# A change to a kernel

A Trainium2 kernel in raw Bass. Each change is traced through the code before it is run; then its result is given, and at the end why.

## The inputs

From the reference program:

~~~python
kernel_name = 'mk_sandwich_d1_jaxref_r8_d37a5f'
~~~

The reference program's inputs, by name, type and shape:

~~~text
L0_attn_x: float32 [1, 2048, 128]
L0_attn_Wq: float32 [128, 128]
L0_attn_bq: float32 [128]
L0_attn_Wk: float32 [128, 128]
L0_attn_bk: float32 [128]
L0_attn_Wv: float32 [128, 128]
L0_attn_bv: float32 [128]
L0_attn_Wo: float32 [128, 128]
L0_attn_bo: float32 [128]
L0_ffn_Wqkv: float32 [6, 128, 3072]
L0_ffn_q_scale: float32 [6, 64]
L0_ffn_k_scale: float32 [6, 64]
L0_ffn_Wo: float32 [6, 1024, 128]
L0_ffn_ln_g: float32 [6, 128]
L0_ffn_ln_b: float32 [6, 128]
L0_ffn_W1: float32 [6, 128, 682]
L0_ffn_b1: float32 [6, 682]
L0_ffn_W2: float32 [6, 341, 128]
L0_ffn_b2: float32 [6, 128]
~~~

## The kernel

This version passes the check below. Parts that the changes do not touch are left out, as marked.

~~~python
from contextlib import ExitStack
import numpy as np
import concourse.bass as bass
from concourse import mybir
F32 = mybir.dt.float32
BF16 = mybir.dt.bfloat16
ALU = mybir.AluOpType
ACT = mybir.ActivationFunctionType
AX = mybir.AxisListType
P = 128
T, C = 2048, 128
NT = T // P
EPS = 1e-5
H1, D1 = 16, 8
HG, NHG = 4, 4
NPAIR = 9
ROWS = NPAIR * D1
QC = 512
NQC = T // QC
SCALE1 = 1.0 / float(np.sqrt(np.float32(D1)))
L, H, DH, W = 6, 16, 64, 32
INNER = H * DH
FF = int(C * 4 * 2 / 3)
WPT = P // W
NTILE = L * NT
PHASES = 4
QK_SCALE = 8.0
NEG = -3.0e38
def constants():
    half = np.arange(0, DH, 2, dtype=np.float64)
    freq = 1.0 / 10000.0 ** (half / DH)
    base = (half + 0.4 * DH) / (1.4 * DH)
    p = np.arange(P)[:, None, None] + P * np.arange(PHASES)[:, None] - P * PHASES // 2
    ang = np.concatenate([p * freq, p * freq], -1)
    grow = base ** (p / (W // 2))
# ... lines 36 to 50 left out
    a = np.arange(W)
    now = np.where(a[None, :] > a[:, None], NEG, 0)
    before = np.where(a[None, :] < a[:, None], NEG, 0)
    pattern = np.zeros((P, 2 * W))
    pattern[:W] = np.concatenate([before, now], 1)
# ... lines 56 to 58 left out
    for m in range(P):
        row = m % W + (0 if m // W % 2 else W)
        select[row, :, m] = 1
    for m in range(W):
        select[W + m, 0, m], select[2 * W + m, 0, m] = 0, 1
    r = np.arange(P)
    tri_q = np.where(r[None, :] > r[:, None], NEG, 0)
    tri_k = np.zeros((P, QC))
    tri_k[:, :QC - P] = NEG
    tri_k[:, QC - P:] = np.where(r[:, None] > r[None, :], NEG, 0)
    f = lambda x: np.ascontiguousarray(x, dtype=np.float32)
    b = lambda x: np.ascontiguousarray((f(x).view(np.uint32) >> 16).astype(np.uint16))
    return {
        "c_rot": f(rot), "c_back": f(back), "c_centre": f(centre), "c_pattern": b(pattern),
        "c_select": b(select), "c_tri_q": b(tri_q), "c_tri_k": b(tri_k),
# ... lines 74 to 76 left out
LEAD = 70
CLOSE = 26
CHUNKS = ((0, 1), (1, 2), (2, 4))
def items_of(unit):
    pieces = [("max", unit, h, t, c) for t in range(4 * unit, 4 * unit + 4) for h in range(HG) for c in range(1 + (t >= NT // 2))]
    return pieces + [("turn", unit)]
def schedule():
    steps = [(qc, kt) for qc in range(NQC) for kt in range(QC // P * (qc + 1))]
# ... lines 85 to 90 left out
    def busy(engine, start, cost):
        clock[engine] = max(clock[engine], start) + cost
        return clock[engine]
    while score < HG * len(every) or part < len(items) or pv < len(every) or pending:
        can = []
        if score < HG * len(every):
            k, qc, kt = every[score // HG]
            if (k, qc) in unit_end:
                at = max(unit_end[k, qc], exp_end[score - 3] if score >= 3 else 0)
                can.append((max(at, clock["pe"]), 0 if clock["act"] < clock["pe"] + 60 else 3, "score"))
        if pv < len(every) and HG * (pv + 1) <= score and not (every[pv][2] == 0 and pending):
            at = exp_end[HG * (pv + 1) - 1]
            if every[pv][2] == 0 and pv:
                at = max(at, pv_end[-1] + 250)
            can.append((max(at, clock["pe"]), 1 if pv + 2 <= score // HG else 2, "pv"))
        if pending:
            can.append((max(pending[0][0], clock["pe"]), 0, "out"))
        if part < len(items) and items[part][0] in stack_end:
            k, kind, unit, *i = items[part]
            at = max(stack_end[k], part_end[part - 2] if part >= 2 else 0)
            if kind == "turn":
                at = max(at, part_end[part - 1] + 50)
            late = maxed < scored + HG * LEAD
            can.append((max(at, clock["pe"]), (0 if late else 2) if clock["dve"] < clock["pe"] + 100 else 4, "part"))
        begin, _, what = min(can, key=lambda c: (max(c[0], clock["pe"] + 8), c[1], c[2]))
        if what == "score":
# ... lines 117 to 120 left out
            if s >= 2:
                end = max(end, pv_end[s - 2] if len(pv_end) > s - 2 else 0)
            exp_end.append(busy("act", end + 15, 10 + 13 * width))
            order.append((k, "score", s % len(steps), score % HG))
# ... lines 125 to 135 left out
        elif what == "out":
            _, k, qc = pending.pop(0)
            busy("dve", busy("pe", begin, 55) + 10, 90)
            order.append((k, "out", qc))
        else:
            k, kind, unit, *i = items[part]
            if kind == "max":
                width = min(8, i[1] + 1 - 8 * i[2])
                part_end.append(busy("dve", busy("pe", begin, 6 * width + 8) + 10, 18 + 13 * width))
                maxed += width
            else:
                part_end.append(busy("dve", busy("pe", begin, 20) + 10, 130))
                unit_end[k, unit] = part_end[-1] + 500
            order.append(items[part])
            part += 1
    after = [(CLOSE, "yT", 0)]
# ... lines 152 to 155 left out
    for s, what, c in sorted(after, key=lambda i: (i[0], i[1] != "xT", i[2])):
        at = next((n for n, i in enumerate(order) if i == (NHG - 1, "score", s, 0)), len(order) - 1)
        order.insert(at, (NHG - 1, what, c))
    order += [(NHG - 1, what, NQC - 1) for what in ("yT", "z", "xT")]
    return steps, order
def build(nc, a, out):
    steps, order = schedule()
    NS = len(steps)
    index = {i: n for n, i in enumerate(i for u in range(NQC) for i in items_of(u))}
    NPC = len(index)
    nc.disable_value_cache = True
    with ExitStack() as ctx:
        def sb(name, shape, dt=F32):
            return ctx.enter_context(nc.sbuf_tensor(name, shape, dt))
        def sem(name):
            return ctx.enter_context(nc.semaphore(name))
        bank = ctx.enter_context(nc.psum_tensor("bank", [P, 8, 512], F32))
        qk_parts = nc.dram_tensor("qk_parts", (2, 3, P, T), BF16, kind="Internal").ap()
        max_parts = nc.dram_tensor("max_parts", (NHG * NQC, 3, HG * 4, P), BF16, kind="Internal").ap()
        x = sb("x", [P, NT, C])
        kept = sb("kept", [P, NT, C])
        ident = sb("ident", [P, P])
        identb = sb("identb", [P, P], BF16)
        stat = sb("stat", [P, 6, NT])
# ... lines 180 to 191 left out
        centre = sb("centre", [P, P])
        mean = sb("mean", [P, 1])
        one = sb("one", [P, 1])
        pattern = sb("pattern", [P, 2 * W], BF16)
# ... lines 196 to 199 left out
        def part(*shape, dt=F32):
            size = int(np.prod(shape)) // (2 if dt == BF16 else 1)
            v = arena[:, used[0]:used[0] + size]
            used[0] += size
            assert used[0] <= 30976, used
            if dt != F32:
                v = v.bitcast(dt)
            if len(shape) == 1:
                return v
            names = "abcdef"[:len(shape)]
            return v.rearrange(f"p ({' '.join(names)}) -> p {' '.join(names)}",
                               **{n: d for n, d in zip(names[1:], shape[1:])})
        qst = part(2, HG, T, dt=BF16)
        kst = part(2, HG, T, dt=BF16)
        ring = part(8, QC)
        _ = part(QC, 4)
# ... lines 216 to 247 left out
        part(2)
        qT = part(8, P)
        kT = part(2, 8, W + P)
        vv = part(2, WPT, 8, DH)
        prob = part(8, 2, 2 * W)
        probT = part(8, P)
        att = part(8, 2, DH)
        attT = part(8, P)
# ... lines 256 to 291 left out
        k_passed = sem("k_passed")
        k_proj = sem("k_proj")
        k_rn = sem("k_rn")
        k_rot = sem("k_rot")
# ... lines 296 to 311 left out
        out_done = sem("out_done")
        pT_read = sem("pT_read")
        pT_ready = sem("pT_ready")
        parts_out = [sem(f"parts_out_{b}") for b in range(4)]
# ... lines 316 to 320 left out
        pv_done = sem("pv_done")
        pv_ready = sem("pv_ready")
        qT_read = sem("qT_read")
        qT_ready = sem("qT_ready")
        q_copied = sem("q_copied")
# ... lines 326 to 328 left out
        q_norm = sem("q_norm")
        q_proj = sem("q_proj")
        q_rn = sem("q_rn")
        q_rot = sem("q_rot")
# ... lines 333 to 344 left out
        s_max = sem("s_max")
        s_ready = sem("s_ready")
        s_rsum = sem("s_rsum")
        s_sub = sem("s_sub")
# ... lines 349 to 355 left out
        v_copied = sem("v_copied")
# ... lines 357 to 392 left out
        NCONST = 12
        NSTACK = 19
        block = ctx.enter_context(nc.Block())
        def weights_q(sp, l):
            sp.dma_start(wqk[:, 0:INNER], a["L0_ffn_Wqkv"][l, :, 0:INNER]).then_inc(wq_loaded, 16)
        def weights_k(sp, l):
            sp.dma_start(wqk[:, INNER:2 * INNER], a["L0_ffn_Wqkv"][l, :, INNER:2 * INNER]).then_inc(wk_loaded, 16)
        def weights_qk(sp, l):
            weights_q(sp, l)
            weights_k(sp, l)
        def weights_v(sp, l):
            sp.dma_start(wv[:, :], a["L0_ffn_Wqkv"][l, :, 2 * INNER:3 * INNER]).then_inc(wv_loaded, 16)
        def weights_o(sp, l):
            sp.dma_start(wo[:, :, :], a["L0_ffn_Wo"][l].rearrange("(k p) n -> p k n", p=P)).then_inc(wo_loaded, 16)
        def weights_1(sp, l):
            sp.dma_start(w1[:, :], a["L0_ffn_W1"][l]).then_inc(w1_loaded, 16)
        def weights_2(sp, l):
            sp.dma_start(w2[:, 0:2], a["L0_ffn_W2"][l, 0:2 * P].rearrange("(k p) n -> p k n", p=P)).then_inc(w2_loaded, 16)
            sp.dma_start(w2[0:FF - 2 * P, 2], a["L0_ffn_W2"][l, 2 * P:FF]).then_inc(w2_loaded, 16)
        def biases(sp):
            with nc.allow_non_contiguous_dma(reason="biases by partition, once"):
                for i in range(2):
                    for c in range(3):
                        m = min(P, FF - P * c)
                        src = a["L0_ffn_b1"][:, FF * i + P * c:FF * i + P * c + m].rearrange("l p -> p l")
                        sp.dma_start(b1[0:m, :, i, c], src).then_inc(bias_in, 16)
                sp.dma_start(b2[:, :], a["L0_ffn_b2"].rearrange("l c -> c l")).then_inc(bias_in, 16)
        def wait(eng, what, value):
            if not isinstance(value, int) or value > 0:
                eng.wait_ge(what, value)
        def on(n, lag):
            return not isinstance(n, int) or 0 <= n - lag < NTILE
        def at(t, l, lag):
            return (t - lag) % NT, l - (1 if t < lag else 0)
        def flat(eng, it):
            for n in range(NTILE + 4):
                it(n, n % NT, n // NT)
        def tab(l, t, s, cs):
            return table[:, t % PHASES, bass.ds(l, 1), s, cs, :]
        def turned_back(t):
            return t > 0 and t % PHASES == 0
        def passes(t, l):
            full = NT - NT // PHASES
            return full * l + sum(i % PHASES != 0 for i in range(t))
        def returns(t, l):
            full = NT // PHASES - 1
            return full * l + sum(turned_back(i) for i in range(t))
        def first_query(qc, kt):
            return P * max(0, kt - QC // P * qc) if qc else 0
        def stack(eng, g, slot, sides, lo, hi, done):
            for s in sides:
                dst = kst if s else qst
                for i in range(3):
                    for j in range(3):
                        r = (3 * i + j) * D1
                        part = qk_parts[s, j if s else i].rearrange("(g h d) t -> d g h t", g=NHG, h=HG)
                        eng.dma_start(dst[r:r + D1, bass.ds(slot, 1), :, lo:hi], part[:, bass.ds(g, 1), :, lo:hi]).then_inc(done, 16)
        def clear_maxima(eng, slot, done):
            eng.dma_start(qst[ROWS:ROWS + 3, bass.ds(slot, 1)],
                          a["c_zeros"].rearrange("r (s h t) -> r s h t", s=1, h=HG)).then_inc(done, 16)
        def ones_row(eng, slot, done):
            eng.dma_start(kst[ROWS:ROWS + 3, slot], a["c_ones"].rearrange("r (h t) -> r h t", h=HG)).then_inc(done, 16)
        @block.sync
        def _(sp):
# ... lines 457 to 463 left out
            def parts(b):
                cols = slice(QC * b, QC * b + QC)
                for s, p3 in ((0, parts_q), (1, parts_k)):
                    for i in range(3):
                        sp.wait_ge(parts_ready, 6 * b + 3 * s + i + 1)
                        sp.dma_start(qk_parts[s, i, :, cols], p3[i][:, cols]).then_inc(parts_out[b], 16)
            def maxima(g, slot, u):
                sp.wait_ge(mpart_ready, NQC * g + u + 1)
                unit = max_parts[bass.ds(NQC * g + u, 1)]
                sp.dma_start(unit.rearrange("g i m q -> m (g i) q"), mpart).then_inc(max_out, 16)
                sp.wait_ge(max_out, 16 * (NQC * g + u + 1))
                wait(sp, max_in, 16 * (NQC * g + u))
                sp.dma_start(qst[ROWS:ROWS + 3, bass.ds(slot, 1), :, QC * u:QC * u + QC],
                             unit.rearrange("g i (h t) q -> i g h (t q)", h=HG)).then_inc(max_in, 16)
# ... lines 478 to 495 left out
            def copied(n, m):
                par = n % 2
                wait(sp, v_read, 2 * n + m + 1)
                for odd in range(2):
                    r = DH * odd
                    sp.dma_start(vv[r:r + W, par, 2 * m], vv[r:r + W, par, 2 * m + 1]).then_inc(v_copied, 16)
                    if m == 0:
                        sp.dma_start(vv[r + W:r + 2 * W, par, 2], vv[r + W:r + 2 * W, par, 1]).then_inc(v_copied, 16)
            def passed(n):
                wait(sp, pv_ready, n)
                wait(sp, v_passed, 32 * n)
                for odd in range(2):
                    r = DH * odd + W
                    sp.dma_start(vv[r:r + W, 1 - n % 2, 0], vv[r:r + W, n % 2, 3]).then_inc(v_passed, 16)
            def ends_layer(m):
                return 0 <= m < NTILE and m % NT == NT - 1 and m // NT + 1 < L
            for n in range(NTILE + 3):
                if ends_layer(n):
                    sp.wait_ge(q_proj, n + 1)
                    weights_q(sp, n // NT + 1)
                if 1 <= n <= NTILE:
# ... lines 517 to 527 left out
                if ends_layer(n):
                    sp.wait_ge(k_proj, n + 1)
                    weights_k(sp, n // NT + 1)
                if ends_layer(n - 3):
# ... lines 532 to 540 left out
        def _(gp):
            gp.dma_start(ident[:, :], a["c_ident"]).then_inc(ident_in, 16)
            for dst, n in ((rot[:, :, :], "rot"), (back[:, :], "back"), (centre[:, :], "centre"), (mean[:, :], "mean"),
                           (pattern[:, :], "pattern"), (select[:, :, :], "select"),
                           (trik, "tri_k"), (triq, "tri_q")):
# ... lines 546 to 576 left out
            gp.wait_ge(oT_read, NHG * NQC)
            gp.memset(kT, 0.0).then_inc(tiles_clear, 1)
            gp.memset(vv, 0.0).then_inc(tiles_clear, 1)
            def it(n, t, l):
                def sine(s, copied, rotated, done):
                    gp.wait_ge(copied, n + 1)
                    wait(gp, rotated, n)
                    gp.tensor_tensor(rots[:, s], raw_qk[:, s], tab(l, t, s, 1).to_broadcast([P, H, DH]), ALU.mult).then_inc(done, 1)
# ... lines 585 to 588 left out
                if on(n, 0) and t % PHASES:
                    gp.wait_ge(kT_read, 2 * n)
                    wait(gp, s_ready, n - 1)
                    last = kT[:, 1 - t % 2, :, P:P + W]
                    gp.tensor_tensor(kT[:, t % 2, :, 0:W], last, one[:, :].unsqueeze(2).to_broadcast([P, 8, W]), ALU.mult).then_inc(k_passed, 1)
                if on(n, 0):
                    gp.wait_ge(k_copied, n + 1)
# ... lines 596 to 600 left out
        def _(act):
            def norm_sqrt(i):
                act.wait_ge(sumsq_ready, i + 1)
                act.activation(stat[:, 5, :], stat[:, 4, :], ACT.Sqrt).then_inc(sqrt_ready, 1)
# ... lines 605 to 619 left out
            def exps(k):
                for s, (qc, kt) in enumerate(steps):
                    lo = first_query(qc, kt)
                    for h in range(HG):
                        u = HG * s + h
                        act.wait_ge(score_ready, HG * NS * k + u + 1)
                        if h == 0:
                            act.wait_ge(pv_done, NS * k + (s - 1 if s >= 2 else 0))
                        act.activation(ring[:, u % 8, lo:QC], bank[:, 4 + u % 3, lo:QC], ACT.Exp,
                                       scale=SCALE1).then_inc(exp_done, 1)
# ... lines 630 to 632 left out
            def scale(i):
                c = slice(4 * (i // 2), 4 * (i // 2) + 4)
                act.wait_ge(mean_square, i + 1)
                act.activation(stat[:, 5, c], stat[:, 4, c], ACT.Ln).then_inc(mean_log, 1)
                act.wait_ge(mean_log, i + 1)
                act.activation(stat[:, 2, c], stat[:, 5, c], ACT.Exp, scale=-0.5).then_inc(scale_ready, 1)
# ... lines 639 to 644 left out
            def it(n, t, l):
                def copied(s, projected, sined, squared, done):
                    act.wait_ge(projected, n + 1)
                    wait(act, sined, n)
                    wait(act, squared, n)
                    act.activation(raw_qk[:, s].rearrange("p h d -> p (h d)"),
                                   bank[:, 2 * s:2 * s + 2, :].rearrange("p b n -> p (b n)"), ACT.Copy).then_inc(done, 1)
                def values(k, m):
                    act.wait_ge(v_proj, 2 * k + m + 1)
                    wait(act, pv_ready, k - 1)
                    wait(act, v_copied, 96 * (k - 1))
                    wait(act, v_passed, 32 * (k - 1))
                    act.activation(vv[:, (t + m) % 2, 2 * m + 1], bank[:, 7, :].rearrange("p (k d) -> p k d", k=8),
                                   ACT.Copy).then_inc(v_read, 1)
                def inverse_norm(s, summed, normed, floor, ln, done):
                    act.wait_ge(summed, n + 1)
                    act.activation(floored[:, s], ss[:, s], ACT.Relu, bias=below[:, 0:1]).then_inc(floor, 1)
                    act.wait_ge(floor, n + 1)
                    act.activation(logs[:, s], floored[:, s], ACT.Ln, bias=tiny[:, 0:1]).then_inc(ln, 1)
                    act.wait_ge(ln, n + 1)
                    wait(act, normed, n)
                    act.activation(rn[:, s], logs[:, s], ACT.Exp, scale=-0.5).then_inc(done, 1)
                def turned(b, src, dst, ready, value, done):
                    act.wait_ge(ready, value)
                    act.activation(dst, bank[:, src + b, :].rearrange("p (k t) -> p k t", k=4), ACT.Copy).then_inc(done, 1)
                if on(n, 0):
                    copied(0, q_proj, q_sin, q_sq, q_copied)
                if on(n, 3):
                    act.activation(fetch[:, 0:1], eps[:, 0:1], ACT.Gelu)
                    act.wait_ge(xg_ready, n - 2)
                    wait(act, a_ready, n - 3)
                    act.activation(xn2[:, :], xcg[:, :], ACT.Identity, bias=ln_b[:, bass.ds(at(t, l, 3)[1], 1)]).then_inc(ln_ready, 1)
                if on(n, 1):
                    values(n - 1, 1)
                    wait(act, s_ready, n - 2)
                    wait(act, k_passed, passes(*at(t, l, 1)))
                    turned(0, 2, kT[:, (t + 1) % 2, 0:4, W:W + P], kT_ready, 2 * (n - 1) + 2, kT_read)
                if on(n, 2):
                    wait(act, wo_ready, n - 2)
                    turned(0, 4, attT[:, 0:4, :], aT_ready, 2 * (n - 2) + 1, attT_read)
                if on(n, 1):
                    turned(1, 2, kT[:, (t + 1) % 2, 4:8, W:W + P], kT_ready, 2 * (n - 1) + 2, kT_read)
                if on(n, 2):
                    turned(1, 4, attT[:, 4:8, :], aT_ready, 2 * (n - 2) + 2, attT_read)
                if on(n, 3):
                    act.wait_ge(gate_ready, n - 2)
                    wait(act, hT_ready, 3 * (n - 3))
                    for c in range(3):
                        m = min(P, FF - P * c)
                        act.activation(gg[0:m, c, :], bank[0:m, 7, P * c:P * c + P], ACT.Gelu,
                                       bias=b1[0:m, bass.ds(at(t, l, 3)[1], 1), 1, c]).then_inc(gelu_ready, 1)
                act.add_instruction(mybir.InstLoadActFuncSet(name=nc.get_next_instruction_name(), act_func_set_id=6))
                if on(n, 0):
                    inverse_norm(0, q_ss, q_norm, q_floor, q_ln, q_rn)
                    copied(1, k_proj, k_sin, k_sq, k_copied)
                if on(n, 1):
                    act.wait_ge(s_sub, n)
                    act.activation(prob[:, :, :, :], prob[:, :, :, :], ACT.Exp).then_inc(s_exp, 1)
                if on(n, 0):
                    wait(act, s_ready, n)
                    turned(1, 0, qT[:, 4:8, :], qT_ready, 2 * n + 1, qT_read)
                    values(n, 0)
                if on(n, 2):
# ... lines 708 to 712 left out
                if on(n, 0):
                    turned(0, 0, qT[:, 0:4, :], qT_ready, 2 * n + 2, qT_read)
                if on(n, 1):
                    wait(act, pv_ready, n - 1)
                    turned(1, 4, probT[:, 4:8, :], pT_ready, 2 * (n - 1) + 2, pT_read)
                if on(n, 2):
                    act.wait_ge(var_ready, n - 1)
# ... lines 720 to 723 left out
                if on(n, 0) and turned_back(t):
                    act.wait_ge(back_ready, returns(t, l) + 1)
                    wait(act, s_ready, n - 1)
                    act.activation(kT[:, t % 2, :, 0:W], bank[:, 6, P:P + 8 * W].rearrange("p (k t) -> p k t", k=8),
                                   ACT.Copy).then_inc(back_read, 1)
                if on(n, 1):
                    turned(0, 4, probT[:, 0:4, :], pT_ready, 2 * (n - 1) + 2, pT_read)
                if on(n, 0):
                    inverse_norm(1, k_ss, k_norm, k_floor, k_ln, k_rn)
# ... lines 733 to 740 left out
        def _(pe):
            mm = pe.matmul
            pe.wait_ge(ident_in, 16)
            for t in range(NT):
                if t == 0:
                    pe.wait_ge(xn_ready, 1)
                last = pe.transpose(bank[:, t // 4, P * (t % 4):P * (t % 4) + P], xn[:, t, :], ident[:, :])
                if t % 4 == 3:
                    last.then_inc(xnT_ready, 1)
            pe.wait_ge(w_in_in, 128)
            for b in range(4):
                pe.wait_ge(xnT_read, b + 1)
                for s in range(2):
                    mm(bank[:, 4 - 4 * s + b, :], w_in[:, s, :], xnT[:, 512 * b:512 * b + 512],
                       start=True, stop=True).then_inc(qk_ready, 1)
            for t in range(NT):
                pe.wait_ge(qk_read, 2 * (t // 4) + 1)
                last = mm(bank[:, 4 + t // 4, P * (t % 4):P * (t % 4) + P], xnT[:, P * t:P * t + P], w_in[:, 2, :],
                          start=True, stop=True)
                if t % 4 == 3:
                    last.then_inc(v_ready, 1)
            def scores_for_max(g, slot, item):
# ... lines 763 to 769 left out
                if g == 0 and (h, t % 4, c) == (0, 0, 0):
                    for n, (first, _) in enumerate(CHUNKS):
                        if first == u:
                            pe.wait_ge(first_in[n], 16 * (18 + 2 * (n == 0)))
                wait(pe, piece_read, NPC * g + i - 1)
                keys = P * (t + 1)
                lo, hi = 1024 * c, min(keys, 1024 * (c + 1))
                for j in range(lo, hi, 512):
                    n = min(512, hi - j)
                    b = 2 * (i % 2) + (j - lo) // 512
                    diagonal = j + n == keys
                    last = mm(bank[:, b, 0:n], qst[:, bass.ds(slot, 1), h, P * t:P * t + P],
                              kst[:, bass.ds(slot, 1), h, j:j + n], start=True, stop=True)
                    if diagonal:
                        last = mm(bank[:, b, n - P:n], identb[:, :], triq, start=False, stop=True, skip_group_check=True)
                last.then_inc(piece_ready, 1)
            def turn_maxima(g, item):
                i = index[item]
                pe.wait_ge(negm_ready, NQC * g + item[1] + 1)
                pe.transpose(bank[0:HG * 4, 2 * (i % 2), 0:P], negm[:, 0:HG * 4], ident[:, :]).then_inc(piece_ready, 1)
            def scores(k, slot, s, h):
                qc, kt = steps[s]
                lo = first_query(qc, kt)
                if (kt, h) == (0, 0):
                    pe.wait_ge(max_in, 16 * (NQC * k + qc + 1))
                u = HG * s + h
                b = 4 + u % 3
                pe.wait_ge(exp_done, HG * NS * k + (u - 2 if u >= 3 else 0))
                r = kt - QC // P * qc
                last = mm(bank[:, b, lo:QC], kst[:, bass.ds(slot, 1), h, P * kt:P * kt + P],
                          qst[:, bass.ds(slot, 1), h, QC * qc + lo:QC * qc + QC], start=True, stop=True)
                if r >= 0:
                    hi = P * (r + 1)
                    last = mm(bank[:, b, lo:hi], identb[:, :], trik[:, QC - hi + lo:QC], start=False, stop=True,
                              skip_group_check=True)
                last.then_inc(score_ready, 1)
            def values(k, s):
                qc, kt = steps[s]
                lo = first_query(qc, kt)
                pe.wait_ge(exp_done, HG * NS * k + HG * (s + 1))
                if s == 0:
                    pe.wait_ge(vcur_ready, k + 1)
                if kt == 0:
                    pe.wait_ge(oT_read, NQC * k + qc)
                for h in range(HG):
                    last = mm(bank[32 * h:32 * h + D1 + 1, 7, lo:QC], vcur[:, kt, h, :], ring[:, (HG * s + h) % 8, lo:QC],
                              start=kt == 0, stop=True, skip_group_check=True)
                last.then_inc(pv_done, 1)
            def turn_output(k, qc):
                pe.wait_ge(o_read, NQC * k + qc + 1)
                for i in range(4):
                    last = pe.transpose(bank[:, 7, P * i:P * i + P], o_sb[:, P * i:P * i + P], ident[:, :])
                last.then_inc(oT_ready, 1)
            pe.wait_ge(identb_ready, 1)
            pe.wait_ge(vaug_ready, 5)
            pe.wait_ge(const_in, 16 * NCONST)
            for k, what, *i in order:
                if what == "score":
                    scores(k, k % 2, *i)
                elif what == "pv":
                    values(k, i[0])
                elif what == "out":
                    turn_output(k, i[0])
                elif what == "max":
                    scores_for_max(k, k % 2, (what, *i))
                elif what == "turn":
                    turn_maxima(k, (what, *i))
                elif what == "yT":
                    c = i[0]
                    if c == 0:
                        pe.wait_ge(piece_read, NHG * NPC)
                    pe.wait_ge(oT_read, NQC * k + c + 1)
                    wait(pe, yT_read, c)
                    for t in range(4):
                        last = pe.transpose(bank[:, 0, P * t:P * t + P], kept[:, 4 * c + t, :], ident[:, :])
                    last.then_inc(yT_ready, 1)
                elif what == "z":
                    c = i[0]
                    pe.wait_ge(yT_read, c + 1)
                    wait(pe, z_read, c)
                    for t in range(4):
                        last = mm(bank[:, 1, P * t:P * t + P], y1T[:, c % 2, P * t:P * t + P], w_in[:, 3, :],
                                  start=True, stop=True)
                    last.then_inc(z_ready, 1)
                elif what == "xT":
                    c = i[0]
                    pe.wait_ge(x_norm, 4 * c + 4)
                    wait(pe, resid_ready, 2 * c)
                    for t in range(4):
                        last = pe.transpose(bank[:, 2, P * t:P * t + P], x[:, 4 * c + t, :], ident[:, :])
                    last.then_inc(xT_ready, 1)
            pe.wait_ge(resid_ready, 8)
            pe.wait_ge(small_ready, 1)
            pe.wait_ge(tiles_clear, 2)
            pe.wait_ge(pattern_ready, 1)
            def it(n, t, l):
                own = slice(P * t, P * t + P)
                def project(s, b):
                    return mm(bank[:, 2 * s + b, :], resid[:, own], wqk[:, 1024 * s + 512 * b:1024 * s + 512 * b + 512],
                              start=True, stop=True)
                def turn(src, out, b, done):
                    for i in range(4 * b, 4 * b + 4):
                        last = pe.transpose(bank[:, out + b, P * (i % 4):P * (i % 4) + P],
                                            src[:, i].rearrange("p h d -> p (h d)"), ident[:, :])
                    last.then_inc(done, 1)
                def value_projection(tv, m):
                    wv2 = wv[:, :].rearrange("p (k h d) -> p k h d", h=2, d=DH)
                    keys = resid[:, P * tv + 2 * W * m:P * tv + 2 * W * m + 2 * W]
                    for odd in range(2):
                        last = mm(bank[DH * odd:DH * odd + DH, 7, :], keys, wv2[:, :, odd, :], start=True, stop=True)
                    last.then_inc(v_proj, 1)
                def project_output(half):
                    for i in range(4 * half, 4 * half + 4):
                        last = mm(bank[:, 2, 0:P], wo[:, i, :], attT[:, i, :], start=i == 0, stop=i == 7, skip_group_check=True)
                    return last
                def hidden(i, b, done):
                    for c in range(3):
                        m = min(P, FF - P * c)
                        last = mm(bank[0:m, b, P * c:P * c + P], w1[:, FF * i + P * c:FF * i + P * c + m], xn2[:, :],
                                  start=True, stop=True)
                    last.then_inc(done, 1)
                pairs = lambda v: v.rearrange("p (k h) d -> p k h d", h=2)
                if on(n, 0):
                    pe.wait_ge(wq_loaded, 16 * (l + 1))
                    wait(pe, x_done, 2 * (n - 15))
                    wait(pe, qT_read, 2 * n - 1)
                    project(0, 1)
                    wait(pe, qT_read, 2 * n)
                    project(0, 0).then_inc(q_proj, 1)
                if on(n, 3):
                    if on(n, 1) and turned_back((t - 1) % NT):
                        pe.wait_ge(back_read, returns(*at(t, l, 1)) + 1)
                    pe.wait_ge(rstd_ready, n - 2)
                    pe.transpose(bank[:, 6, 0:P], rstd.to_broadcast([P, P]), ident[:, :]).then_inc(rb_ready, 1)
                if on(n, 2):
                    pe.wait_ge(pT_read, 2 * (n - 1))
                    pe.wait_ge(v_copied, 96 * (n - 1))
                    wait(pe, v_passed, 32 * (n - 2))
                    mm(bank[:, 4, 0:1], ident[:, :], mean[:, :], start=True, stop=True)
                    for i in range(8):
                        for j in range(WPT):
                            for odd in range(2):
                                r = DH * odd
                                last = mm(bank[W * j:W * j + W, 4 + odd, DH * i:DH * i + DH], probT[r:r + DH, i, W * j:W * j + W],
                                          vv[r:r + DH, t % 2, j, i, :], start=True, stop=True)
                    last.then_inc(pv_ready, 1)
                if on(n, 1):
                    tv, lv = at(t, l, 1)
                    pe.wait_ge(wv_loaded, 16 * (lv + 1))
                    pe.wait_ge(v_read, 2 * (n - 1) + 1)
                    value_projection(tv, 1)
                    pe.wait_ge(k_norm, n)
                    turn(pairs(qkr[:, 1]), 2, 1, kT_ready)
                    turn(pairs(qkr[:, 1]), 2, 0, kT_ready)
                if on(n, 2):
                    pe.wait_ge(att_ready, n - 1)
                    turn(att, 4, 0, aT_ready)
                    turn(att, 4, 1, aT_ready)
                if on(n, 3):
                    pe.wait_ge(w1_loaded, 16 * (at(t, l, 3)[1] + 1))
                    pe.wait_ge(ln_ready, n - 2)
                    if on(n, 1):
                        pe.wait_ge(v_read, 2 * n)
                    hidden(1, 7, gate_ready)
                if on(n, 2):
                    pe.wait_ge(wo_loaded, 16 * (at(t, l, 2)[1] + 1))
                    if on(n, 1):
                        pe.wait_ge(kT_read, 2 * n - 1)
                    pe.wait_ge(attT_read, 2 * (n - 2) + 1)
                    project_output(0)
                if on(n, 3):
                    hidden(0, 6, a_ready)
                if on(n, 2):
                    pe.wait_ge(attT_read, 2 * (n - 1))
                    project_output(1).then_inc(wo_ready, 1)
                if on(n, 1):
                    ts, ls = at(t, l, 1)
                    pe.wait_ge(qT_read, 2 * n)
                    pe.wait_ge(kT_read, 2 * n)
                    if ts % PHASES:
                        pe.wait_ge(k_passed, passes(ts, ls) + 1)
                    elif turned_back(ts):
                        pe.wait_ge(back_read, returns(ts, ls) + 1)
                    for odd in range(2):
                        mm(bank[:, 4 + odd, :], select[:, 1 if ts else 0, :], pattern8[:, :, :], start=True, stop=True)
                    k5 = kT[:, ts % 2].rearrange("p k (w c) -> p k w c", c=W)
                    for i in range(8):
                        for j in range(WPT):
                            for odd in range(2):
                                r = DH * odd
                                keys = k5[r:r + DH, i, j:j + 2] if j % 2 else k5[r:r + DH, i, j + 1:j - 1 if j else None:-1]
                                last = mm(bank[W * j:W * j + W, 4 + odd, 2 * W * i:2 * W * i + 2 * W],
                                          qT[r:r + DH, i, W * j:W * j + W], keys,
                                          start=False, stop=True, skip_group_check=True)
                    last.then_inc(s_ready, 1)
                if on(n, 0):
                    pe.wait_ge(wk_loaded, 16 * (l + 1))
                    wait(pe, xm_ready, 2 * (n - 1))
                    project(1, 0)
                    project(1, 1).then_inc(k_proj, 1)
                if on(n, 3):
                    pe.wait_ge(hT_ready, 3 * (n - 2))
                    pe.wait_ge(w2_loaded, 32 * (at(t, l, 3)[1] + 1))
                    for c in range(3):
                        m = min(P, FF - P * c)
                        last = mm(bank[:, 6, 3 * P:4 * P], w2[0:m, c, :], hT[0:m, c, :], start=c == 0, stop=c == 2)
                    last.then_inc(w2_ready, 1)
                if on(n, 0):
                    pe.wait_ge(q_norm, n + 1)
                    turn(pairs(qkr[:, 0]), 0, 1, qT_ready)
                    pe.wait_ge(wv_loaded, 16 * (l + 1))
                    wait(pe, v_read, 2 * n)
                    wait(pe, gelu_ready, 3 * (n - 2))
                    value_projection(t, 0)
                    turn(pairs(qkr[:, 0]), 0, 0, qT_ready)
                if on(n, 2):
                    tk = at(t, l, 2)[0]
                    pe.wait_ge(xm_ready, 2 * (n - 1))
                    wait(pe, x_done, 2 * (n - 2))
                    mm(bank[:, 6, 0:P], centre[:, :], mid[:, P * tk:P * tk + P], start=True, stop=True).then_inc(xc_ready, 1)
                if on(n, 1):
                    pe.wait_ge(s_exp, n)
                    turn(prob, 4, 0, pT_ready)
                    turn(prob, 4, 1, pT_ready)
                if on(n, 2):
                    pe.wait_ge(xsq_ready, n - 1)
                    pe.wait_ge(xc_read, n - 1)
                if on(n, 0) and turned_back(t):
                    pe.wait_ge(kT_read, 2 * n)
                    mm(bank[:, 6, P:P + 8 * W], back[:, :], kT[:, 1 - t % 2, :, P:P + W], start=True, stop=True).then_inc(back_ready, 1)
                if on(n, 2):
                    mm(bank[:, 6, 3 * P:3 * P + 1], xsq[:, :], mean[:, :], start=True, stop=True).then_inc(var_ready, 1)
            flat(pe, it)
            pe.wait_ge(x_done, 2 * NTILE)
            for t in range(NT):
                for h in range(2):
                    r = 64 * h
                    last = pe.transpose(bank[:, 2 * h + t // 8, 64 * (t % 8):64 * (t % 8) + 64],
                                        resid[r:r + 64, P * t + h:P * t + h + P], ident[r:r + 64, r:r + 64])
                    if t % 8 == 7:
                        last.then_inc(last_ready, 1)
        @block.vector
        def _(ve):
            count = [0]
            def step(ins):
                count[0] += 1
                ins.then_inc(vec_step, 1)
                ve.wait_ge(vec_step, count[0])
            def over(s, n):
                return stat[:, s, :].unsqueeze(2).to_broadcast([P, NT, n])
            def norm(i, src, dst, work):
                step(ve.tensor_reduce(stat[:, 0, :], src, AX.X, ALU.add))
                step(ve.tensor_scalar(stat[:, 1, :], stat[:, 0, :], -1.0 / C, None, ALU.mult))
                step(ve.tensor_tensor(dst, src, over(1, C), ALU.add))
                step(ve.tensor_tensor(work, dst, dst, ALU.mult))
                step(ve.tensor_reduce(stat[:, 3, :], work, AX.X, ALU.add))
                ve.tensor_scalar(stat[:, 4, :], stat[:, 3, :], 1.0 / C, EPS, ALU.mult, ALU.add).then_inc(sumsq_ready, 1)
                ve.wait_ge(sqrt_ready, i + 1)
                step(ve.reciprocal(stat[:, 4, :], stat[:, 5, :]))
            ve.wait_ge(x_in, 16)
            norm(0, x[:, :, :], xn, raw_q.rearrange("p (t c) -> p t c", t=NT))
            ve.tensor_tensor(xn, xn, over(4, C), ALU.mult).then_inc(xn_ready, 1)
            ve.wait_ge(ident_in, 16)
            ve.tensor_copy(identb[:, :], ident[:, :]).then_inc(identb_ready, 1)
            step(ve.memset(vaug[:, :, :, D1:D1 + 1], 1.0))
            step(ve.memset(pmax, NEG))
            step(ve.memset(negm, 0.0))
            ve.wait_ge(const_in, 16 * NCONST)
            ve.tensor_copy(pattern8[:, :, :], pattern[:, :].unsqueeze(1).to_broadcast([P, 8, 2 * W])).then_inc(pattern_ready, 1)
            for b in range(4):
                cols = slice(QC * b, QC * b + QC)
                for s, raw, p3 in ((0, raw_q, parts_q), (1, raw_k, parts_k)):
                    ve.wait_ge(qk_read, 2 * b + s + 1)
                    for i in range(3):
                        ve.tensor_copy(p3[i][:, cols], raw[:, cols]).then_inc(parts_ready, 1)
                        if i < 2:
                            ve.wait_ge(parts_ready, 6 * b + 3 * s + i + 1)
                            step(ve.tensor_tensor(raw[:, cols], raw[:, cols], p3[i][:, cols], ALU.subtract))
            ve.wait_ge(w_in_in, 128)
            for b in range(4):
                ve.wait_ge(v_ready, b + 1)
                bias = b_vo[:, 0:1, :].rearrange("p o (h d) -> p o h d", h=H1).to_broadcast([P, 4, H1, D1])
                ve.tensor_tensor(vaug[:, 4 * b:4 * b + 4, :, 0:D1],
                                 bank[:, 4 + b, :].rearrange("p (t h d) -> p t h d", t=4, h=H1), bias, ALU.add).then_inc(vaug_ready, 1)
            ve.wait_ge(vaug_ready, 4)
            ve.memset(bank[:, 7, :], 0.0).then_inc(vaug_ready, 1)
            ve.wait_ge(vaug_ready, 5)
            def max_piece(g, item):
                _, u, h, t, c = item
                i = index[item]
                n = min(P * (t + 1) - 1024 * c, 1024)
                ve.wait_ge(piece_ready, NPC * g + i + 1)
                src = bank[:, 2 * (i % 2):2 * (i % 2) + 2, :].rearrange("p b n -> p (b n)")[:, 0:n]
                m = HG * 4 * u + 4 * h + t % 4
                ve.tensor_reduce(pmax[:, m, c:c + 1], src, AX.X, ALU.max).then_inc(piece_read, 1)
            def split_maxima(g, item):
# ... lines 1066 to 1071 left out
                ve.wait_ge(max_step, 4 * done + 1)
                ve.tensor_scalar(m, m, -1.0, None, ALU.mult).then_inc(negm_ready, 1)
                ve.wait_ge(piece_ready, NPC * g + i + 1)
                wait(ve, max_out, 16 * done)
# ... lines 1076 to 1085 left out
            def close(b):
                c = slice(4 * b, 4 * b + 4)
                each = lambda s: stat[:, s, c].unsqueeze(2).to_broadcast([P, 4, C])
                def chunk_norm(i, src, dst):
                    step(ve.tensor_reduce(stat[:, 0, c], src, AX.X, ALU.add))
                    step(ve.tensor_scalar(stat[:, 1, c], stat[:, 0, c], -1.0 / C, None, ALU.mult))
                    step(ve.tensor_tensor(dst, src, each(1), ALU.add))
                    step(ve.tensor_tensor(zsq[:, c], dst, dst, ALU.mult))
                    step(ve.tensor_reduce(stat[:, 3, c], zsq[:, c], AX.X, ALU.add))
                    ve.tensor_scalar(stat[:, 4, c], stat[:, 3, c], 1.0 / C, EPS, ALU.mult, ALU.add).then_inc(mean_square, 1)
                    ve.wait_ge(scale_ready, i + 1)
# ... lines 1097 to 1104 left out
                for t in range(4 * b, 4 * b + 4):
                    ve.tensor_scalar(x[:, t, :], x[:, t, :], stat[:, 2, t:t + 1], None, ALU.mult).then_inc(x_norm, 1)
            def group_values(k):
                ve.tensor_copy(vcur, vaug[:, :, bass.ds(HG * k, HG), :]).then_inc(vcur_ready, 1)
# ... lines 1109 to 1155 left out
            def by_head(v):
                return v.rearrange("p (h k) -> p h k", h=2)
            def it(n, t, l):
                def cosine(s, copied, turned, done):
                    ve.wait_ge(copied, n + 1)
                    wait(ve, turned, 2 * n)
                    ve.tensor_tensor(qkr[:, s], bank[:, 2 * s:2 * s + 2, :].rearrange("p b (h d) -> p (b h) d", d=DH),
                                     tab(l, t, s, 0).to_broadcast([P, H, DH]), ALU.mult).then_inc(done, 1)
                def sum_squares(s, squared, scaled, done):
                    ve.wait_ge(squared, n + 1)
                    wait(ve, scaled, n)
                    ve.tensor_reduce(ss[:, s], sq, AX.X, ALU.add).then_inc(done, 1)
                def rotated(s, cosined, sined, done):
                    ve.wait_ge(cosined, n + 1)
                    ve.wait_ge(sined, n + 1)
                    halves = lambda v: v.rearrange("p h (u f) -> p h u f", u=2)
                    ve.tensor_tensor(halves(qkr[:, s]), halves(qkr[:, s]), halves(rots[:, s])[:, :, ::-1, :], ALU.add).then_inc(done, 1)
                def normalised(k, s, rotated, scaled, done):
                    ve.wait_ge(rotated, k + 1)
                    ve.wait_ge(scaled, k + 1)
                    ve.tensor_tensor(qkr[:, s], qkr[:, s], rn[:, s].unsqueeze(2).to_broadcast([P, H, DH]), ALU.mult).then_inc(done, 1)
# ... lines 1177 to 1181 left out
                if on(n, 3):
                    ve.wait_ge(rb_ready, n - 2)
                    ve.wait_ge(xc_read, n - 2)
                    wait(ve, ln_ready, n - 3)
                    ve.scalar_tensor_tensor(out=xcg[:, :], in0=bank[:, 6, 0:P], scalar=ln_g[:, bass.ds(at(t, l, 3)[1], 1)], in1=xc[:, :],
                                            op0=ALU.mult, op1=ALU.mult).then_inc(xg_ready, 1)
                if on(n, 2):
                    ve.wait_ge(pv_ready, n - 1)
                    ve.wait_ge(s_rsum, n - 1)
                    wait(ve, aT_ready, 2 * (n - 2))
# ... lines 1192 to 1197 left out
                if on(n, 2):
                    c = P * at(t, l, 2)[0]
                    ve.wait_ge(wo_ready, n - 1)
                    for h in range(2):
                        r, o = 64 * h, c + h
                        ve.tensor_tensor(mid[r:r + 64, o:o + P], bank[r:r + 64, 2, 0:P], resid[r:r + 64, o:o + P], ALU.add).then_inc(xm_ready, 1)
                if on(n, 3):
                    ve.wait_ge(a_ready, n - 2)
                    wait(ve, w2_ready, n - 3)
                    for c in range(3):
                        m = min(P, FF - P * c)
                        ve.wait_ge(gelu_ready, 3 * (n - 3) + c + 1)
                        ve.scalar_tensor_tensor(out=hT[0:m, c, :], in0=bank[0:m, 6, P * c:P * c + P],
                                                scalar=b1[0:m, bass.ds(at(t, l, 3)[1], 1), 0, c], in1=gg[0:m, c, :],
                                                op0=ALU.add, op1=ALU.mult).then_inc(hT_ready, 1)
                if on(n, 0):
                    normalised(n, 0, q_rot, q_rn, q_norm)
                if on(n, 1):
                    ve.wait_ge(s_ready, n)
                    ve.tensor_reduce(by_head(smax), s4, AX.X, ALU.max).then_inc(s_max, 1)
                    ve.wait_ge(s_max, n)
                    wait(ve, pT_ready, 2 * (n - 1))
                    ve.tensor_tensor(p4, s4, by_head(smax).unsqueeze(3).to_broadcast([P, 2, 8, 2 * W]), ALU.subtract).then_inc(s_sub, 1)
                if on(n, 3):
                    tg, lg = at(t, l, 3)
                    ve.wait_ge(w2_ready, n - 2)
                    for h in range(2):
# ... lines 1225 to 1242 left out
_INS = ["L0_attn_x"] + [f"L0_attn_{k}{n}" for n in "qkvo" for k in "Wb"] + [
    f"L0_ffn_{n}" for n in ("Wqkv", "q_scale", "k_scale", "Wo", "ln_g", "ln_b", "W1", "b1", "W2", "b2")]
def kernel(**inputs):
    import concourse.bacc as bacc
    from concourse.bass_utils import run_bass_kernel_spmd
    nc = bacc.Bacc("TRN2", target_bir_lowering=False, num_devices=1)
    arrays, aps = {}, {}
    data = {n: np.ascontiguousarray(inputs[n]) for n in _INS} | constants()
    for name, v in data.items():
        arrays[f"in_{name}"] = v
        aps[name] = nc.dram_tensor(f"in_{name}", v.shape, mybir.dt.from_np(v.dtype), kind="ExternalInput").ap()
        if v.dtype == np.uint16:
            aps[name] = aps[name].bitcast(BF16)
    out = nc.dram_tensor("out_0", (1, T, C), F32, kind="ExternalOutput").ap()
    build(nc, aps, out)
    r = run_bass_kernel_spmd(nc, [arrays], core_ids=[0])
    return r.results[0]["out_0"]
~~~

## The check

Each version is built for the chip and then run in the instruction-level simulator with its race detector on. The run must end, and the outputs must be finite and agree with the reference within bounds. A version can fail by a data race, a semaphore race, a deadlock, NaN or inf, wrong values, a read of memory that it has not written, or a refusal by the build. The simulator fills memory that was never written with NaN and refuses most reads of bytes that still belong to an earlier tile.

## Change 1, to the kernel above

~~~diff
--- before.py
+++ after.py
@@ -889,13 +889,31 @@
                                   start=True, stop=True)
                     last.then_inc(done, 1)
                 pairs = lambda v: v.rearrange("p (k h) d -> p k h d", h=2)
+                def attend(first):
+                    for i in range(first, first + 4):
+                        for j in range(WPT):
+                            for odd in range(2):
+                                r = DH * odd
+                                last = mm(bank[W * j:W * j + W, 4 + odd, DH * i:DH * i + DH], probT[r:r + DH, i, W * j:W * j + W],
+                                          vv[r:r + DH, t % 2, j, i, :], start=True, stop=True)
+                    return last
+                def scores(first):
+                    ts = at(t, l, 1)[0]
+                    k5 = kT[:, ts % 2].rearrange("p k (w c) -> p k w c", c=W)
+                    for i in range(first, first + 4):
+                        for j in range(WPT):
+                            for odd in range(2):
+                                r = DH * odd
+                                keys = k5[r:r + DH, i, j:j + 2] if j % 2 else k5[r:r + DH, i, j + 1:j - 1 if j else None:-1]
+                                last = mm(bank[W * j:W * j + W, 4 + odd, 2 * W * i:2 * W * i + 2 * W],
+                                          qT[r:r + DH, i, W * j:W * j + W], keys,
+                                          start=False, stop=True, skip_group_check=True)
+                    return last
                 if on(n, 0):
                     pe.wait_ge(wq_loaded, 16 * (l + 1))
                     wait(pe, x_done, 2 * (n - 15))
                     wait(pe, qT_read, 2 * n - 1)
                     project(0, 1)
-                    wait(pe, qT_read, 2 * n)
-                    project(0, 0).then_inc(q_proj, 1)
                 if on(n, 3):
                     if on(n, 1) and turned_back((t - 1) % NT):
                         pe.wait_ge(back_read, returns(*at(t, l, 1)) + 1)
@@ -905,14 +923,12 @@
                     pe.wait_ge(pT_read, 2 * (n - 1))
                     pe.wait_ge(v_copied, 96 * (n - 1))
                     wait(pe, v_passed, 32 * (n - 2))
-                    mm(bank[:, 4, 0:1], ident[:, :], mean[:, :], start=True, stop=True)
-                    for i in range(8):
-                        for j in range(WPT):
-                            for odd in range(2):
-                                r = DH * odd
-                                last = mm(bank[W * j:W * j + W, 4 + odd, DH * i:DH * i + DH], probT[r:r + DH, i, W * j:W * j + W],
-                                          vv[r:r + DH, t % 2, j, i, :], start=True, stop=True)
-                    last.then_inc(pv_ready, 1)
+                    attend(4)
+                if on(n, 0):
+                    wait(pe, qT_read, 2 * n)
+                    project(0, 0).then_inc(q_proj, 1)
+                if on(n, 2):
+                    attend(0).then_inc(pv_ready, 1)
                 if on(n, 1):
                     tv, lv = at(t, l, 1)
                     pe.wait_ge(wv_loaded, 16 * (lv + 1))
@@ -952,21 +968,15 @@
                         pe.wait_ge(back_read, returns(ts, ls) + 1)
                     for odd in range(2):
                         mm(bank[:, 4 + odd, :], select[:, 1 if ts else 0, :], pattern8[:, :, :], start=True, stop=True)
-                    k5 = kT[:, ts % 2].rearrange("p k (w c) -> p k w c", c=W)
-                    for i in range(8):
-                        for j in range(WPT):
-                            for odd in range(2):
-                                r = DH * odd
-                                keys = k5[r:r + DH, i, j:j + 2] if j % 2 else k5[r:r + DH, i, j + 1:j - 1 if j else None:-1]
-                                last = mm(bank[W * j:W * j + W, 4 + odd, 2 * W * i:2 * W * i + 2 * W],
-                                          qT[r:r + DH, i, W * j:W * j + W], keys,
-                                          start=False, stop=True, skip_group_check=True)
-                    last.then_inc(s_ready, 1)
+                    scores(0)
                 if on(n, 0):
                     pe.wait_ge(wk_loaded, 16 * (l + 1))
+                    project(1, 1)
+                if on(n, 1):
+                    scores(4).then_inc(s_ready, 1)
+                if on(n, 0):
                     wait(pe, xm_ready, 2 * (n - 1))
-                    project(1, 0)
-                    project(1, 1).then_inc(k_proj, 1)
+                    project(1, 0).then_inc(k_proj, 1)
                 if on(n, 3):
                     pe.wait_ge(hT_ready, 3 * (n - 2))
                     pe.wait_ge(w2_loaded, 32 * (at(t, l, 3)[1] + 1))
~~~

### Trace

1. The diff, hunk by hunk.
 - `attend(first)` and `scores(first)` are new helpers holding the old loops for four of the eight `i` (banks 4 and 5).
 - `project(0, 0)` (bank 0, `q_proj`) and its `qT_read` wait move down, behind the `rstd` transpose (bank 6) and `attend(4)`.
 - The one-column `mm(bank[:, 4, 0:1], ident, mean)` is dropped. The old pv loop becomes `attend(4)`, `project(0, 0)`, `attend(0)`, with `pv_ready` on the last.
 - The score loop becomes `scores(0)`, `project(1, 1)` (bank 3), `scores(4)` with `s_ready`, then the `xm_ready` wait and `project(1, 0)` (bank 2) with `k_proj`.

2. Names. `it` defines a local `scores(first)`, while the enclosing PE function has `scores(k, slot, s, h)`. The old calls run in the enclosing scope, and the new calls run inside `it`, so neither reaches the wrong function. `ts` is recomputed inside the helper by `at(t, l, 1)[0]`, equal to the branch's `ts`. `first` = 0 and 4 cover `i` = 0..7 once each.

3. Is the removed matmul needed? It writes column 0 of bank 4, which `attend` at `i` = 0, odd = 0 then overwrites for all four `j`. Every pv matmul has `start=True`, so none depends on a bit or datum it left. Bank 5 never had such a matmul. Its waits (`pT_read`, `v_copied`, `v_passed`) remain in front of `attend(4)`. It carries no increment, so no count changes.

4. Written bits in pv. `attend(4)` writes columns 256..511 of both banks and `attend(0)` writes 0..255. Each `start=True` clears bits in the bank's quadrant but not data, as the Trainium skill's PSUM page states, and nothing accumulates here. `project(0, 0)` clears bank 0 only. The reversed half order therefore leaves the same 512 columns.

5. Row tiles. odd = 0 reads partitions 0..63 and writes bank 4; odd = 1 reads 64..127 and writes bank 5. No bank gets two row tiles in the loop. The inserted projections use all rows but target banks 0 and 3. In `scores` the preceding full-row pattern matmul writes banks 4 and 5 just as before.

6. Written bits in the scores. `mm(bank[:, 4 + odd, :], select..., pattern8, start=True)` sets all 512 columns of both banks; `scores(0)` adds onto columns 0..255. Does `project(1, 1)` with `start=True` wipe the bits for `scores(4)`? Its output is `bank[:, 3, :]`, and the clear is limited to that bank, so columns 256..511 of banks 4 and 5 still accumulate.

7. `project(1, 1)` now precedes the wait on `xm_ready`. That semaphore marks VectorE's read of `bank[r:r + 64, 2, 0:P]`, which is bank 2. Bank 3's last users are the K transposes turned out by ScalarE: `turned(1, 2, ...)` increments `kT_read`, and `pe.wait_ge(kT_read, 2 * n)` stands before the pattern. For n = 5 that is 10, both halves of tiles 0..4. The earlier `cosine` and `copied` reads of bank 3 for tile n-1 lie behind `k_norm` n through `k_rot`, `k_sin` and `k_copied`. At n = 0 no block of an earlier tile exists and the order is as before. `project(1, 0)` keeps its wait: n = 5 waits for 8, which is tiles 0..3, including the bank 2 output of tile 3.

8. Operands of the moved projections. `wk_loaded` still precedes `project(1, 1)`, and `wq_loaded` with `x_done` still precedes both Q projections. Reloading waits on `k_proj` and `q_proj`, which sit on the later projection each time. The Trainium skill's TensorE page says matmuls start and complete in program order, so the single increment covers both banks.

9. Do `pv_ready` and `s_ready` still cover everything? Both are on the second half's last matmul, after the first half in program order. ScalarE overwrites `probT` after `pv_ready` n-1, and `qT` after `s_ready` n; VectorE reads banks 4 and 5 after them. All reads of `probT`, `vv`, `qT` and `kT` are included. Counts stay one per tile.

10. Deadlock at `q_proj`: it now follows more waits. In PE trip n these are `back_read`, `rstd_ready` n-2, `pT_read` 2(n-1), `v_copied` 96(n-1) and `v_passed` 32(n-2). ScalarE reaches `copied(0, q_proj, ...)` at the head of its trip n. The `pT_read` values come from its trip n-1: at n = 15, tile 13's `turned(1, 4, ...)` and `turned(0, 4, ...)` in trip 14, reaching 28. `back_read` for tile n-1 is also in its trip n-1. The lines giving `rstd_ready` are unseen; the ScalarE wait `var_ready >= n-1` in `on(n, 2)` fits production one trip earlier.

11. The sync queue at a layer's end. At n = 15 it waits `q_proj` >= 16 before its own trip's copies. PE trip 15 then needs `v_copied` 96*14 (tiles 0..13) and `v_passed` 32*13. The copy calls are left out, but their guard `1 <= n <= NTILE` fits tile n-1 in trip n: tile 13's second half would be in trip 14, ahead of the wait. Its source `v_read` 28 comes from `values(n - 1, 1)` in ScalarE trip 14. `passed(12)` waits `pv_ready` 12, produced by PE trip 13. No printed line closes a cycle. First trips: at n = 0 and 1 no `attend` runs, so `q_proj` only waits on `qT_read`.

12. Deadlock at `s_ready` and `k_proj`. `scores(4)` now sits behind `wk_loaded`. At n = 16, that load follows `k_proj` 16 from PE trip 15, so it needs nothing from `s_ready` 16 in the printed queue. `k_proj` n+1 still waits `xm_ready` 2(n-1); VectorE issues that addition before its `s_ready` wait, and its predecessor `wo_ready` n-1 is already issued by PE. ScalarE's wait on `k_proj` precedes its `s_sub` wait, and nothing PE needs before `k_proj` comes after that point.

13. Last trips. n = NTILE = 96: `on(n, 0)` is false, so `attend(4)` then `attend(0)` run back to back, as do `scores(0)` and `scores(4)`. Of the changed parts, n = 97 runs pv only. Totals reach 96 for `pv_ready` and `s_ready`. All matmul shapes and partition starts equal the old ones, so no operand newly becomes illegal.

14. Weighing. The riskiest new access is `project(1, 1)` into bank 3 before `xm_ready`; `pe.wait_ge(kT_read, 2 * n)` closes it. The remaining doubt is an unseen producer in the sync queue or of `rstd` that follows `q_proj` in the same trip. The printed guards point the other way, so the forecast is a pass.

Verdict before the run: it passes the check (chance of passing: 85 in 100).

### Result

The version passed the check. It also gave the right result on a Trainium2 chip.

## Why change 1 passed

A near version failed with a data race:

~~~text
PsumBankConflict: PSUM bank conflict (core 0): PE WRITE(bank) and the earlier Activation READ(bank) both use PSUM bank 4, partitions 0-31, and nothing orders them: the earlier instruction is Activation instruction #721 and engine PE is only synchronized with Activation instructions through #720.
Prior Instruction I-4525 : ACT Activation wait:S[pT_ready]>=2 out=[dt.float32@arena_set+20996:[[30976, 128], [1, 512]]] in=[dt.float32@bank_set+2048:[[4096, 128], [1, 512]], 0, 1, 0] func=ActivationFunctionType.Copy  update:S[pT_read]++1
[cut]
~~~

From that version to this one:

~~~diff
--- before.py
+++ after.py
@@ -921,5 +921,5 @@
                     pe.transpose(bank[:, 6, 0:P], rstd.to_broadcast([P, P]), ident[:, :]).then_inc(rb_ready, 1)
                 if on(n, 2):
-                    pe.wait_ge(pT_read, 2 * (n - 1) - 1)
+                    pe.wait_ge(pT_read, 2 * (n - 1))
                     pe.wait_ge(v_copied, 96 * (n - 1))
                     wait(pe, v_passed, 32 * (n - 2))
@@ -929,5 +929,4 @@
                     project(0, 0).then_inc(q_proj, 1)
                 if on(n, 2):
-                    pe.wait_ge(pT_read, 2 * (n - 1))
                     attend(0).then_inc(pv_ready, 1)
                 if on(n, 1):
~~~

The riskiest place is `attend(4)`. It picks half of the `i` values, but the bank comes from `4 + odd`, so it writes both banks 4 and 5. ScalarE drains those banks separately: `turned(1, 4, probT[:, 4:8, :], ...)` reads bank 5 first, and `turned(0, 4, probT[:, 0:4, :], ...)` reads bank 4 last. Each adds one to `pT_read`, so only `2 * (n - 1)` covers both reads.

The near version waited for `2 * (n - 1) - 1` before `attend(4)`, enough for the `probT[:, 4:8]` operands but not for bank 4, and put the full wait before `attend(0)`. The message fits: the earlier Activation reads `bank_set+2048`, which at 512 words a bank is bank 4, and increments `pT_read`; PE is synchronised only through #720, and this read is #721. The wait `pT_ready>=2` places it at the first tile, where the near wait asks for 1.

The rule is in the Trainium skill's PSUM page: two engines must be kept apart by bank × quadrant, disjoint columns included. This version's `pe.wait_ge(pT_read, 2 * (n - 1))` before `attend(4)` does that.

Likewise `project(1, 1)` may precede the `xm_ready` wait, since it writes bank 3 and `pe.wait_ge(kT_read, 2 * n)` stands before it.

The trace in hindsight. The forecast was right. Step 3 kept the deciding wait ("remain in front of `attend(4)`") and step 4 noted both banks, but no step asked which ScalarE read frees bank 4; the near version fell there.

Step 7 is false in "the order is as before" at n = 0: the old order was `project(1, 0)`, `project(1, 1)`, and the new one is reversed. It is harmless, since the two write banks 2 and 3 and `k_proj` follows both. Step 11 is inexact in "`q_proj` only waits on `qT_read`" at n = 0 and 1: `wq_loaded` is waited for as well, and at n = 0 the helper `wait` skips the `qT_read` values -1 and 0. That too is harmless, since these waits are the old ones.

Steps 10 and 11 rested on left-out lines, the `rstd_ready` producer and the copy calls; step 12 also leaned on the partly printed sync queue. The pass settles those deadlock doubts.

To carry over. When a matmul loop is split and a drain semaphore's wait is split with it, check which PSUM banks each half writes, not only which operand half it reads, and wait for every reader of those banks.
